# A change to a kernel

A Trainium2 kernel in Tile for eight cores. Each change is traced through the code before it is run; then its result is given, and at the end why.

## The inputs

From the reference program:

~~~python
kernel_name = 'mk_flamingo_gated_d1_seqx_r4_7cdfb2'
~~~

The reference program's inputs, by name, type and shape, before any split over the cores:

~~~text
x: bfloat16 [8, 512, 256]
ctx_512: bfloat16 [8, 512, 128]
g_xattn: bfloat16 [1]
g_ffn: bfloat16 [1]
L0_xattn_Wq: bfloat16 [256, 1024]
L0_xattn_Wk: bfloat16 [128, 1024]
L0_xattn_Wv: bfloat16 [128, 1024]
L0_xattn_Wo: bfloat16 [1024, 256]
L0_xattn_bo: bfloat16 [256]
L0_ffn_gate_w: bfloat16 [8, 256]
L0_ffn_expert_w: bfloat16 [8, 256, 256]
L0_ffn_expert_b: bfloat16 [8, 256]
~~~

## The kernel

This version passes the check below. Lines that stand in the diff are not repeated here, as marked.

~~~python
from contextlib import ExitStack
from concourse import mybir
from concourse.masks import make_identity
F32 = mybir.dt.float32
BF = mybir.dt.bfloat16
ACTF = mybir.ActivationFunctionType
ALU = mybir.AluOpType
ET = mybir.EngineType
NT = 4
# ... lines 10 to 16 stand in the diff
def kernel(tc, ins, outs):
    nc = tc.nc
# ... lines 19 to 26 stand in the diff
        c_sb = cst.tile([128, NT, 128], BF, name="c_sb")
        wqa = cst.tile([128, 2, 512], BF, name="wqa")
        wqb = cst.tile([128, 2, 512], BF, name="wqb")
        wkk = cst.tile([128, 1024], BF, name="wkk")
        wv = cst.tile([128, 1024], BF, name="wv")
        wo = cst.tile([128, 8, 256], BF, name="wo")
        ew = cst.tile([128, 2, 256], BF, name="ew")
        ewc = cst.tile([128, 2, 256], BF, name="ewc")
        wmine = cst.tile([128, 2, 256], BF, name="wmine")
        WeT = cst.tile([128, 8, 2, 256], BF, name="WeT")
        gw = cst.tile([8, 256], BF, name="gw")
        gwc = cst.tile([8, 256], BF, name="gwc")
        eb = cst.tile([128, 256], BF, name="eb")
        bo = cst.tile([128, 256], BF, name="bo")
        gg = cst.tile([128, 2], BF, name="gg")
# ... lines 42 to 47 stand in the diff
        Q0 = [cst.tile([128, 128], BF, name=f"Q0{p}") for p in range(NP)]
        KT = [cst.tile([128, 512], BF, name=f"KT{p}") for p in range(NP)]
        QT = [cst.tile([128, 384], BF, name=f"QT{p}") for p in range(NP)]
        gT = cst.tile([128, 2, 16], BF, name="gT")
        bot = cst.tile([128, 256], F32, name="bot")
        xb = cst.tile([128, NT, 256], F32, name="xb")
        rall = cst.tile([128, NT, H], F32, name="rall")
        cbbs = [cst.tile([128, 128], BF, name=f"cbb{i}") for i in range(2)]
        every = [cst.tile([128, 8, 256], BF, name=f"every{t}") for t in range(NT)]
        ys = [cst.tile([128, 256], BF, name=f"y{t}") for t in range(NT)]
        On = [cst.tile([128, H, 64], BF, name=f"On{t}") for t in range(NT)]
        ones = cst.tile([128, 1], BF, name="ones")
        okr = cst.tile([128, 2, NT * H], F32, name="okr")
        okb = cst.tile([128, 1], BF, name="okb")
        cnt = cst.tile([1, 32], BF, name="cnt")
        flags = cst.tile([1, 8, 32], BF, name="flags")
# ... lines 64 to 76 stand in the diff
        nc.sync.dma_start(out=wqb[:], in_=wqr[:, :, 512:1024])
        nc.sync.dma_start(out=ew[:], in_=ins["L0_ffn_expert_w"][0].rearrange("(h p) l -> p h l", p=128))
# ... lines 79 to 89 stand in the diff
        for _ in range(30):
            nc.tensor.matmul(warm[:], lhsT=dmy[:], rhs=dmy[:], start=True, stop=True)
        def evac(eng, dst, src):
            if eng == "A":
                nc.scalar.copy(dst, src)
            else:
# ... lines 96 to 203 stand in the diff
            q = Q0[p][rows, :] if nt == 0 else QT[p][rows, (nt - 1) * 128:nt * 128]
            s = psS.tile([128, 512], F32, name="s2", tag="s")
            nc.tensor.matmul(s[:], lhsT=q, rhs=KT[p][rows, :], start=True, stop=True)
            nm = wk.tile([128, 1], F32, name="nm2")
            l = wk.tile([128, 1], F32, name="l2")
            t = pp.tile([128, 512], BF, name="P2", tag="P")
            u = pp.tile([128, NT, 128], BF, name="PT2", tag="P")
            nc.vector.tensor_reduce(nm[:], s[:], mybir.AxisListType.X, ALU.max)
            nc.vector.tensor_scalar(nm[:], nm[:], -0.125, None, ALU.mult)
            nc.scalar.activation(t[:], s[:], ACTF.Exp, bias=nm[:], scale=0.125, accum_out=l[:])
            ps = mtile([128, NT, 128], BF, "ps")
            for m in range(NT):
                nc.tensor.transpose(ps[:, m, :], t[:, m * 128:(m + 1) * 128], ident[:])
            nc.vector.tensor_copy(u[:], ps[:])
            o = mtile([128, 64], F32, "o")
            for m in range(NT):
# ... lines 220 to 449 stand in the diff
            with tc.collective(replica_groups=[list(range(8))], shared_outs=[e[:] for e in every], sems=NT) as c2:
                for nt in range(NT):
# ... lines 452 to 465 stand in the diff
~~~

## The check

Each version is built for the chip and then run in the instruction-level simulator with its race detector on. The run must end, and the outputs must be finite and agree with the reference within bounds. A version can fail by a data race, a semaphore race, a deadlock, NaN or inf, wrong values, a read of memory that it has not written, or a refusal by the build. The simulator fills memory that was never written with NaN and refuses most reads of bytes that still belong to an earlier tile. Tile gives a tile its slot at its first write; tiles of one tag take their slots in the order in which the code first writes them, while other ready work may be reordered; a deadlock over slots is found when the kernel is built.

## Change 1, to the kernel above

~~~diff
--- before.py
+++ after.py
@@ -10,7 +10,33 @@
 H = 16
 NP = 8
 R_MIN, R_MAX = 1e-15, 1e15
-GROUPS = [(0, 2), (2, 4), (4, 6), (6, 8)]
+ACT_EXPERTS = [(7,), (7,), (7,), (4, 5, 6, 7)]
+ORDER = """
+st.3 st.1 ct st.2 ce.A st.0 K.6 ve.1 ve.0 K.1 pw.1 Ke.6.D K.7 Ke.1.A K.5 Ke.7.D pw.0 K.0 Ke.5.A
+V.1.1 xh.1 Ke.0.A K.2 xh.2 xt.1 xh.3 Ve.1.1.A xt.2 xe.1.D Ke.2.D xe.2.A xt.3 K.3 tg xe.3.A K.4 bot
+gc Ke.3.A V.3.1 Q.4.1 Ke.4.A Ve.3.1.D Q.7.1 xb.3 Qe.4.1.A Q.1.1 xh.0 Qe.7.1.A xb.2 cen.0 Q.0.1
+Qe.1.1.A Q.2.1 xb.0 Qe.0.1.A cen.1 Q.5.1 Qe.2.1.A xb.1 Q.6.1 Qe.5.1.D V.0.0 Qe.6.1.A V.2.0 Ve.0.0.D
+V.2.1 Ve.2.0.A wt S.13 Ve.2.1.D V.0.1 E.13 we xt.0 Q.3.1 Ve.0.1.D ws V.1.0 Qe.3.1.A S.8 xe.0.D
+Ve.1.0.D Q.4.0 E.8 Q.6.0 Q.0.0 Qe.4.0.D S.12 Qe.6.0.D Qe.0.0.D Q.5.0 E.12 Q.7.0 Q.1.0 Qe.5.0.D S.4
+Qe.7.0.D Qe.1.0.D Q.2.0 V.3.0 E.4 Qe.2.0.D S.0 Ve.3.0.D Q.3.0 gt E.0 AV.12 Qe.3.0.D S.5 ge AV.13 E.5
+S.1 R.1.2 AV.8 AV.0 E.1 S.2 OT.1.2 AV.4 E.2 OE.1.2.D S.3 AV.1 E.3 AV.5 R.0.0 S.6 AV.2 R.0.2 E.6
+OT.0.0 S.7 OE.0.0.D AV.3 E.7 AV.6 R.0.1 S.9 OT.0.2 E.9 AV.7 OE.0.2.D OT.0.1 S.10 R.0.3 W.0.0
+OE.0.1.A E.10 OT.0.3 W.0.1 OE.0.3.D W.0.2 W.0.3 S.11 X.0 S.14 E.11 AV.9 XS.0 XT.0 AV.10 XE.0.D E.14
+PW.0 S.15 XF.0 LG.0 R.1.0 AV.11 TR.0 E.15 F.0.0 RT.0 F.0.1 R.1.1 RE.0 S.16 CB.0 OT.1.1 E.16 S.19
+OE.1.1.D CC.0 F.0.2 FA.0.0 E.19 FA.0.1 AV.14 AV.15 FA.0.2 CT.0 S.23 CE.0 S.20 FA.0.3 E.23 F.0.3
+R.1.3 OT.1.0 FA.0.4 FB.0.7 OT.1.3 S.21 OE.1.0.D E.20 FA.0.5 W.1.0 OE.1.3.D W.1.1 FA.0.6 W.1.2 E.21
+W.1.3 BI.0 TM.0.7 X.1 S.17 Y.0 S.22 E.17 AV.16 XS.1 SD.0 XT.1 AV.20 AV.21 XE.1.D E.22 PW.1 XF.1
+AV.17 LG.1 S.18 R.2.2 TR.1 F.1.0 E.18 R.2.0 AV.22 RT.1 OT.2.2 AV.23 OE.2.2.A S.29 RE.1 R.2.3 AV.18
+E.29 AV.19 CB.1 OT.2.3 OT.2.0 S.24 OE.2.3.D CC.1 OE.2.0.A FA.1.0 S.27 E.24 W.2.0 R.2.1 F.1.1 FA.1.1
+E.27 OT.2.1 S.28 FA.1.2 F.1.2 OE.2.1.D FA.1.3 E.28 W.2.1 FA.1.4 W.2.2 W.2.3 FA.1.5 CT.1 F.1.3 CE.1
+X.2 BI.1 S.25 FB.1.7 FA.1.6 S.26 XS.2 E.25 TM.1.7 XT.2 AV.28 XE.2.D AV.29 PW.2 Y.1 E.26 LG.2 S.30
+XF.2 SD.1 AV.24 R.3.2 TR.2 AV.25 E.30 AV.26 RT.2 AV.27 S.31 R.3.0 RE.2 F.2.0 E.31 CB.2 AV.30 R.3.1
+OT.3.2 CC.2 OE.3.2.A AV.31 FA.2.0 OT.3.1 OT.3.0 R.3.3 OE.3.1.A OE.3.0.A F.2.1 FA.2.1 GD W.3.0 OT.3.3
+CT.2 FA.2.2 W.3.1 OE.3.3.A W.3.2 CE.2 FA.2.3 GM W.3.3 F.2.3 GE X.3 GS F.2.2 XS.3 FB.2.7 XT.3 XE.3.A
+XF.3 PW.3 LG.3 F.3.2 FA.2.4 TR.3 RT.3 F.3.0 FA.2.5 RE.3 BI.2 TM.2.7 GR F.3.3 F.3.1 CB.3 FA.2.6
+FB.3.4 CC.3 FA.3.0 FB.3.6 CT.3 Y.2 FB.3.7 FA.3.1 FB.3.5 SD.2 CE.3 FA.3.2 BI.3 TM.3.4 TM.3.5 FA.3.3
+TM.3.6 TM.3.7 Y.3 SD.3
+"""
 def input_shard_spec():
     c = ("core_a", "core_b", "hbm")
     return {"x": (c, None, None), "ctx_512": (c, None, None), "L0_ffn_expert_w": (c, None, None)}
@@ -19,8 +45,8 @@
     out = outs[0]
     with ExitStack() as st:
         cst = st.enter_context(tc.tile_pool(name="cst", bufs=1))
-        wk = st.enter_context(tc.tile_pool(name="wk", bufs=2))
-        pp = st.enter_context(tc.tile_pool(name="pp", bufs=4))
+        wk = st.enter_context(tc.tile_pool(name="wk", bufs=4))
+        pp = st.enter_context(tc.tile_pool(name="pp", bufs=6))
         psS = st.enter_context(tc.psum_pool(name="psS", bufs=2))
         psM = st.enter_context(tc.psum_pool(name="psM", bufs=4))
         x_sb = cst.tile([128, NT, 256], BF, name="x_sb")
@@ -42,6 +68,7 @@
         ident = cst.tile([128, 128], BF, name="ident")
         mhalf = cst.tile([128, 1], F32, name="mhalf")
         V1 = cst.tile([128, NT, H, 66], BF, name="V1")
+        junk = cst.tile([128, 1], F32, name="junk")
         tg = cst.tile([128, 2], F32, name="tg")
         cT = cst.tile([128, 512], BF, name="cT")
         xT = cst.tile([128, 2, 512], BF, name="xT")
@@ -64,13 +91,15 @@
         mn = cst.tile([1, 1], F32, name="mn")
         redo = cst.tile([1, 1], mybir.dt.int32, name="redo")
         main = st.enter_context(ExitStack())
-        main.enter_context(tc.manual_schedule(engines={ET.SP}))
-        nc.gpsimd.memset(eb[:], 0.0)
+        pro = main.enter_context(ExitStack())
+        pro.enter_context(tc.manual_schedule(engines={ET.PE, ET.Activation, ET.DVE, ET.Pool, ET.SP}))
+        nc.gpsimd.memset(mhalf[:], -0.5)
         wqr = ins["L0_xattn_Wq"].rearrange("(k p) f -> p k f", p=128)
         nc.sync.dma_start(out=x_sb[:], in_=ins["x"][0].rearrange("(t p) f -> p t f", p=128))
         nc.scalar.dma_start(out=c_sb[:], in_=ins["ctx_512"][0].rearrange("(p t) f -> p t f", t=NT))
         nc.sync.dma_start(out=wkk[:], in_=ins["L0_xattn_Wk"][:, :])
         nc.scalar.dma_start(out=wqa[:], in_=wqr[:, :, 0:512])
+        nc.scalar.activation(junk[:], mhalf[:], ACTF.Exp)
         nc.sync.dma_start(out=wv[:], in_=ins["L0_xattn_Wv"][:, :])
         nc.sync.dma_start(out=gg[:, 0:1], in_=ins["g_xattn"][:].partition_broadcast(128))
         nc.sync.dma_start(out=gg[:, 1:2], in_=ins["g_ffn"][:].partition_broadcast(128))
@@ -79,11 +108,13 @@
         nc.sync.dma_start(out=gw[:], in_=ins["L0_ffn_gate_w"][:, :])
         nc.sync.dma_start(out=bo[:], in_=ins["L0_xattn_bo"][:].partition_broadcast(128))
         nc.sync.dma_start(out=wo[:], in_=ins["L0_xattn_Wo"].rearrange("(k p) f -> p k f", p=128))
-        nc.sync.dma_start(out=eb[0:8, :], in_=ins["L0_ffn_expert_b"][:, :])
         dmy = cst.tile([128, 128], BF, name="dmy")
         nc.vector.memset(dmy[:], 0.0)
         make_identity(nc, ident[:])
-        nc.gpsimd.memset(mhalf[:], -0.5)
+        nc.gpsimd.memset(eb[:], 0.0)
+        for c in cbbs:
+            nc.gpsimd.memset(c[:], 0.0)
+        nc.sync.dma_start(out=eb[0:8, :], in_=ins["L0_ffn_expert_b"][:, :])
         nc.gpsimd.memset(ones[:], 1.0)
         nc.gpsimd.memset(V1[:, :, :, 64:66], 1.0)
         warm = psS.tile([128, 128], F32, name="warm", tag="s")
@@ -96,108 +127,243 @@
                 nc.vector.tensor_copy(dst, src)
         def mtile(shape, dt, name):
             return psM.tile(shape, dt, name=name, tag="m")
-        def ctxT(eng):
-            ps = mtile([128, 512], BF, "ps")
-            for t in range(NT):
-                nc.tensor.transpose(ps[:, t * 128:(t + 1) * 128], c_sb[:, t, :], ident[:])
-            evac(eng, cT[:], ps[:])
-        lnb = {}
+        def mtile(shape, dt, name):
+            return psM.tile(shape, dt, name=name, tag="m")
+        main.enter_context(tc.manual_schedule(engines={ET.PE, ET.Activation, ET.DVE, ET.Pool, ET.SP}))
+        cc = main.enter_context(tc.collective(replica_groups=[list(range(8))], shared_outs=[e[:] for e in every] + [flags[:], WeT[:]], sems=NT + 2))
+        def send(nt, cc=cc):
+            cc.remote_dma_broadcast_einops(every[nt][:], ys[nt][:], remote_sem=cc.sems[nt], repeat="R p f -> S p R f")
+            cc.wait_inc(cc.sems[nt], 16, acquire=[every[nt][:]])
+            nc.sync.dma_start(out=out[:, nt * 128:(nt + 1) * 128, :].rearrange("r p f -> p r f"), in_=every[nt][:])
         mvs = cst.tile([128, NT, 2], F32, name="mvs")
         ves = cst.tile([128, NT], F32, name="ves")
         rss = cst.tile([128, NT], F32, name="rss")
-        def ln1_stats(t):
-            st6 = cst.tile([128, 6], F32, name=f"st6{t}")
-            nc.vector.bn_stats(st6[:], x_sb[:, t, :])
-            nc.vector.bn_aggr(mvs[:, t, :], st6[:])
-        def ln1_rstd(a, b):
-            nc.vector.tensor_scalar(ves[:, a:b], mvs[:, a:b, 1], 1e-5, None, ALU.add)
-            nc.gpsimd.tensor_tensor(rss[:, a:b], ves[:, a:b], mhalf[:].to_broadcast([128, b - a]), ALU.pow)
-        def ln1_xh(t):
-            xh = cst.tile([128, 256], BF, name=f"xh{t}")
-            nc.vector.tensor_scalar(xh[:], x_sb[:, t, :], mvs[:, t, 0:1], rss[:, t:t + 1], ALU.subtract, ALU.mult)
-            lnb[t] = xh
-        def ln1_xt(t, eng):
-            xh = lnb[t]
-            ps = mtile([128, 2, 128], BF, "ps")
-            for k in range(2):
-                nc.tensor.transpose(ps[:, k, :], xh[:, k * 128:(k + 1) * 128], ident[:])
-            evac(eng, xT[:, :, t * 128:(t + 1) * 128], ps[:])
-        def kproj(p, eng="D"):
-            ps = mtile([128, 512], F32, "ps")
-            nc.tensor.matmul(ps[:], lhsT=wkk[:, p * 128:(p + 1) * 128], rhs=cT[:], start=True, stop=True)
-            evac(eng, KT[p][:], ps[:])
-        def qproj(p, part, eng):
-            lo, hi = (0, 128) if part == 0 else (128, 512)
-            ps = mtile([128, hi - lo], F32, "ps")
-            w = wqa if p < 4 else wqb
-            o = (p % 4) * 128
-            for k in range(2):
-                nc.tensor.matmul(ps[:], lhsT=w[:, k, o:o + 128], rhs=xT[:, k, lo:hi], start=k == 0, stop=k == 1)
-            evac(eng, (Q0 if part == 0 else QT)[p][:], ps[:])
-        def vproj(m, hf, eng):
-            ps = mtile([128, 8, 64], F32, "ps")
-            nc.tensor.matmul(ps[:], lhsT=cT[:, m * 128:(m + 1) * 128], rhs=wv[:, hf * 512:(hf + 1) * 512], start=True, stop=True)
-            evac(eng, V1[:, m, hf * 8:(hf + 1) * 8, 0:64], ps[:])
+        L = {}
+        def evac(eng, dst, src):
+            if eng == "A":
+                nc.scalar.copy(dst, src)
+            else:
+                nc.vector.tensor_copy(dst, src)
         def center(dst, src, n):
             st6 = wk.tile([128, 6], F32, name="cst6")
             mv = wk.tile([128, 2], F32, name="cmv")
             nc.vector.bn_stats(st6[0:n, :], src)
             nc.vector.bn_aggr(mv[0:n, :], st6[0:n, :])
             nc.vector.tensor_scalar(dst, src, mv[0:n, 0:1], None, ALU.subtract)
-        def wet():
-            for oh in range(2):
-                center(ewc[:, oh, :], ew[:, oh, :], 128)
-            ps = mtile([128, 2, 2, 128], BF, "ps")
+        def s_st(t):
+            st6 = cst.tile([128, 6], F32, name=f"st6{t}")
+            nc.vector.bn_stats(st6[:], x_sb[:, t, :])
+            nc.vector.bn_aggr(mvs[:, t, :], st6[:])
+        def s_ve(q):
+            a, b = (0, 1) if q == 0 else (1, NT)
+            nc.vector.tensor_scalar(ves[:, a:b], mvs[:, a:b, 1], 1e-5, None, ALU.add)
+        def s_pw(q):
+            a, b = (0, 1) if q == 0 else (1, NT)
+            nc.gpsimd.tensor_tensor(rss[:, a:b], ves[:, a:b], mhalf[:].to_broadcast([128, b - a]), ALU.pow)
+        def s_xh(t):
+            L["xh", t] = xh = cst.tile([128, 256], BF, name=f"xh{t}")
+            nc.vector.tensor_scalar(xh[:], x_sb[:, t, :], mvs[:, t, 0:1], rss[:, t:t + 1], ALU.subtract, ALU.mult)
+        def s_xt(t):
+            L["xt", t] = ps = mtile([128, 2, 128], BF, "ps")
+            for k in range(2):
+                nc.tensor.transpose(ps[:, k, :], L["xh", t][:, k * 128:(k + 1) * 128], ident[:])
+        def s_xe(t, eng):
+            evac(eng, xT[:, :, t * 128:(t + 1) * 128], L["xt", t][:])
+        def s_ct():
+            L["ct"] = ps = mtile([128, 512], BF, "ps")
+            for t in range(NT):
+                nc.tensor.transpose(ps[:, t * 128:(t + 1) * 128], c_sb[:, t, :], ident[:])
+        def s_ce(eng):
+            evac(eng, cT[:], L["ct"][:])
+        def s_K(p):
+            L["K", p] = ps = mtile([128, 512], F32, "ps")
+            nc.tensor.matmul(ps[:], lhsT=wkk[:, p * 128:(p + 1) * 128], rhs=cT[:], start=True, stop=True)
+        def s_Ke(p, eng):
+            evac(eng, KT[p][:], L["K", p][:])
+        def s_Q(p, part):
+            lo, hi = (0, 128) if part == 0 else (128, 512)
+            L["Q", p, part] = ps = mtile([128, hi - lo], F32, "ps")
+            w = wqa if p < 4 else wqb
+            o = (p % 4) * 128
+            for k in range(2):
+                nc.tensor.matmul(ps[:], lhsT=w[:, k, o:o + 128], rhs=xT[:, k, lo:hi], start=k == 0, stop=k == 1)
+        def s_Qe(p, part, eng):
+            evac(eng, (Q0 if part == 0 else QT)[p][:], L["Q", p, part][:])
+        def s_V(m, hf):
+            L["V", m, hf] = ps = mtile([128, 8, 64], F32, "ps")
+            nc.tensor.matmul(ps[:], lhsT=cT[:, m * 128:(m + 1) * 128], rhs=wv[:, hf * 512:(hf + 1) * 512], start=True, stop=True)
+        def s_Ve(m, hf, eng):
+            evac(eng, V1[:, m, hf * 8:(hf + 1) * 8, 0:64], L["V", m, hf][:])
+        def s_cen(oh):
+            center(ewc[:, oh, :], ew[:, oh, :], 128)
+        def s_wt():
+            L["wt"] = ps = mtile([128, 2, 2, 128], BF, "ps")
             for k in range(2):
                 for oh in range(2):
                     nc.tensor.transpose(ps[:, k, oh, :], ewc[:, oh, k * 128:(k + 1) * 128], ident[:])
-            evac("D", wmine[:], ps[:].rearrange("p k o l -> p k (o l)"))
+        def s_we():
+            nc.vector.tensor_copy(wmine[:], L["wt"][:].rearrange("p k o l -> p k (o l)"))
+        def s_ws():
             cc.remote_dma_broadcast_einops(WeT[:], wmine[:], remote_sem=cc.sems[NT + 1], repeat="R p k f -> S p R k f")
             cc.wait_inc(cc.sems[NT + 1], 16, acquire=[WeT[:]])
-        def gate():
+        def s_gc():
             center(gwc[:], gw[:], 8)
-            ps = mtile([128, 2, 8], BF, "ps")
+        def s_gt():
+            L["gt"] = ps = mtile([128, 2, 8], BF, "ps")
             for k in range(2):
                 nc.tensor.transpose(ps[:, k, :], gwc[:, k * 128:(k + 1) * 128], ident[0:8, 0:8])
-            evac("D", gT[:, :, 0:8], ps[:])
-            nc.vector.tensor_scalar(gT[:, :, 8:16], ps[:], -1.0, None, ALU.mult)
-        def xbias():
+        def s_ge():
+            nc.vector.tensor_copy(gT[:, :, 0:8], L["gt"][:])
+            nc.vector.tensor_scalar(gT[:, :, 8:16], L["gt"][:], -1.0, None, ALU.mult)
+        def s_tg():
+            nc.scalar.activation(tg[:], gg[:], ACTF.Tanh)
+        def s_bot():
             nc.gpsimd.tensor_scalar(bot[:], bo[:], tg[:, 0:1], None, ALU.mult)
-            for t in range(NT):
-                nc.gpsimd.tensor_tensor(xb[:, t, :], x_sb[:, t, :], bot[:], ALU.add)
-        S, P, O = {}, {}, {}
-        def scores(i):
+        def s_xb(t):
+            nc.gpsimd.tensor_tensor(xb[:, t, :], x_sb[:, t, :], bot[:], ALU.add)
+        def s_S(i):
             nt, p = divmod(i, NP)
-            s = psS.tile([128, 2, NT, 128], F32, name="s", tag="s")
+            L["S", i] = s = psS.tile([128, 2, NT, 128], F32, name="s", tag="s")
             q = Q0[p][:, :] if nt == 0 else QT[p][:, (nt - 1) * 128:nt * 128]
             for m in range(NT):
                 for a in range(2):
                     nc.tensor.matmul(s[:, a, m, :], lhsT=KT[p][a * 64:(a + 1) * 64, m * 128:(m + 1) * 128],
                                      rhs=q[a * 64:(a + 1) * 64, :], start=True, stop=True)
-            S[i] = s
-        def expo(i):
-            t = pp.tile([128, 2, NT, 128], BF, name="P", tag="P")
-            nc.scalar.activation(t[:], S.pop(i)[:], ACTF.Exp, scale=0.125)
-            P[i] = t
-        def av(i):
+        def s_E(i):
+            L["P", i] = t = pp.tile([128, 2, NT, 128], BF, name="P", tag="P")
+            nc.scalar.activation(t[:], L["S", i][:], ACTF.Exp, scale=0.125)
+        def s_AV(i):
             nt, p = divmod(i, NP)
-            g = next(k for k, (a, b) in enumerate(GROUPS) if a <= p < b)
-            p0, p1 = GROUPS[g]
-            if p == p0:
-                O[nt, g] = psM.tile([128, 4, 65], F32, name="o", tag="m")
-            o = O[nt, g]
-            t = P.pop(i)
+            if p % 2 == 0:
+                L["O", nt, p // 2] = psM.tile([128, 4, 65], F32, name="o", tag="m")
+            o = L["O", nt, p // 2]
             for a in range(2):
                 h = 2 * p + a
                 for m in range(NT):
-                    nc.tensor.matmul(o[:, h - 2 * p0, :], lhsT=t[:, a, m, :], rhs=V1[:, m, h, 0:65],
+                    nc.tensor.matmul(o[:, h % 4, :], lhsT=L["P", i][:, a, m, :], rhs=V1[:, m, h, 0:65],
                                      start=m == 0, stop=m == NT - 1)
-            if p == p1 - 1:
-                nh = 2 * (p1 - p0)
-                r = rall[:, nt, 2 * p0:2 * p1]
-                nc.vector.reciprocal(r, o[:, 0:nh, 64])
-                nc.vector.tensor_tensor(On[nt][:, 2 * p0:2 * p1, :], o[:, 0:nh, 0:64],
-                                        r.unsqueeze(2).to_broadcast([128, nh, 64]), ALU.mult)
+        def s_R(nt, g):
+            o = L["O", nt, g]
+            r = rall[:, nt, 4 * g:4 * g + 4]
+            nc.vector.reciprocal(r, o[:, :, 64])
+            nc.vector.tensor_tensor(On[nt][:, 4 * g:4 * g + 4, :], o[:, :, 0:64],
+                                    r.unsqueeze(2).to_broadcast([128, 4, 64]), ALU.mult)
+        def s_OT(nt, g):
+            if ("OT", nt) not in L:
+                L["OT", nt] = cst.tile([128, 8, 128], BF, name=f"OT{nt}")
+            L["ot", nt, g] = ps = mtile([128, 2, 128], BF, "ps")
+            for j in range(2):
+                k = 2 * g + j
+                nc.tensor.transpose(ps[:, j, :], On[nt][:, 2 * k:2 * k + 2, :], ident[:])
+        def s_OE(nt, g, eng):
+            evac(eng, L["OT", nt][:, 2 * g:2 * g + 2, :], L["ot", nt, g][:])
+        def s_W(nt, g):
+            if g == 0:
+                L["W", nt] = mtile([128, 256], F32, "wops")
+            for k in (2 * g, 2 * g + 1):
+                nc.tensor.matmul(L["W", nt][:], lhsT=L["OT", nt][:, k, :], rhs=wo[:, k, :], start=k == 0, stop=k == 7)
+        def s_X(nt):
+            L["x1b", nt] = x1b = wk.tile([128, 256], BF, name="x1b")
+            nc.vector.scalar_tensor_tensor(x1b[:], L["W", nt][:], tg[:, 0:1], xb[:, nt, :], ALU.mult, ALU.add)
+        def s_XS(nt):
+            st6 = wk.tile([128, 6], F32, name="st6b")
+            mv = wk.tile([128, 2], F32, name="mvb")
+            L["ve", nt] = ve = wk.tile([128, 1], F32, name="veb")
+            nc.vector.bn_stats(st6[:], L["x1b", nt][:])
+            nc.vector.bn_aggr(mv[:], st6[:])
+            nc.vector.tensor_scalar(ve[:], mv[:, 1:2], 1e-5, None, ALU.add)
+        def s_XF(nt):
+            L["acc", nt] = x1 = wk.tile([128, 256], F32, name="x1")
+            nc.vector.scalar_tensor_tensor(x1[:], L["W", nt][:], tg[:, 0:1], xb[:, nt, :], ALU.mult, ALU.add)
+        def s_PW(nt):
+            L["rstd", nt] = rstd = wk.tile([128, 1], F32, name="rstdb")
+            nc.gpsimd.tensor_tensor(rstd[:], L["ve", nt][:], mhalf[:], ALU.pow)
+        def s_XT(nt):
+            L["xt2", nt] = ps = mtile([128, 2, 128], BF, "ps")
+            for k in range(2):
+                nc.tensor.transpose(ps[:, k, :], L["x1b", nt][:, k * 128:(k + 1) * 128], ident[:])
+        def s_XE(nt, eng):
+            L["x2T", nt] = x2T = wk.tile([128, 2, 128], BF, name="x2T")
+            evac(eng, x2T[:], L["xt2", nt][:])
+        def s_LG(nt):
+            L["lg", nt] = lg = mtile([128, 16], F32, "lg")
+            for k in range(2):
+                nc.tensor.matmul(lg[:], lhsT=L["x2T", nt][:, k, :], rhs=gT[:, k, :], start=k == 0, stop=k == 1)
+        def s_RT(nt):
+            lg, rstd = L["lg", nt], L["rstd", nt]
+            L["lgs", nt] = lgs = wk.tile([128, 8], F32, name="lgs")
+            L["mx", nt] = mx = wk.tile([128, 8], F32, name="mx")
+            L["nm", nt] = nm = wk.tile([128, 1], F32, name="nm")
+            nc.vector.tensor_scalar(lgs[:], lg[:, 0:8], rstd[:], None, ALU.mult)
+            nc.vector.tensor_reduce(nm[:], lg[:, 8:16], mybir.AxisListType.X, ALU.min)
+            nc.vector.max(mx[:], lgs[:])
+            nc.vector.tensor_scalar(nm[:], nm[:], rstd[:], None, ALU.mult)
+        def s_TR(nt):
+            L["tr", nt] = tr = wk.tile([128, 1], F32, name="tr")
+            nc.gpsimd.tensor_tensor(tr[:], tg[:, 1:2], L["rstd", nt][:], ALU.mult)
+        def s_RE(nt):
+            L["ex", nt] = ex = wk.tile([128, 8], F32, name="ex")
+            L["se", nt] = se = wk.tile([128, 1], F32, name="se")
+            nc.scalar.activation(ex[:], L["lgs", nt][:], ACTF.Exp, bias=L["nm", nt][:], accum_out=se[:])
+        def s_CB(nt):
+            L["rs", nt] = rs = wk.tile([128, 1], F32, name="rsr")
+            L["mk", nt] = mk = wk.tile([128, 8], F32, name="mk")
+            L["cb", nt] = cb = wk.tile([128, 8], F32, name="cb")
+            nc.vector.reciprocal(rs[:], L["se", nt][:])
+            nc.vector.scalar_tensor_tensor(mk[:], L["lgs", nt][:], L["mx", nt][:, 1:2], L["ex", nt][:], ALU.is_ge, ALU.mult)
+            nc.vector.tensor_scalar(cb[:], mk[:], rs[:], L["tr", nt][:], ALU.mult, ALU.mult)
+        def s_CC(nt):
+            nc.gpsimd.tensor_scalar(cbbs[nt % 2][:, 0:8], L["mk", nt][:], L["rs", nt][:], tg[:, 1:2], ALU.mult, ALU.mult)
+        def s_CT(nt):
+            L["ct", nt] = ps = mtile([128, 128], BF, "ps")
+            nc.tensor.transpose(ps[:], cbbs[nt % 2][:], ident[:])
+        def s_CE(nt):
+            L["cbT", nt] = cbT = wk.tile([128, 128], BF, name="cbT")
+            nc.vector.tensor_copy(cbT[:], L["ct", nt][:])
+        def s_F(nt, g):
+            if nt == NT - 1 and g >= 2:
+                ps = psS.tile([128, 2, 256], F32, name="sf", tag="s")
+            else:
+                ps = mtile([128, 2, 256], F32, "ps")
+            for k in range(2):
+                nc.tensor.matmul(ps[:], lhsT=L["x2T", nt][:, k, :], rhs=WeT[:, 2 * g:2 * g + 2, k, :], start=k == 0, stop=k == 1)
+            L["f", nt, g] = ps
+        def s_FA(nt, e):
+            nxt = wk.tile([128, 256], F32, name=f"acc{e % 2}")
+            nc.vector.scalar_tensor_tensor(nxt[:], L["f", nt, e // 2][:, e % 2, :], L["cb", nt][:, e:e + 1], L["acc", nt][:],
+                                           ALU.mult, ALU.add)
+            L["acc", nt] = nxt
+        def s_FB(nt, e):
+            L["tmp", nt, e] = tmp = wk.tile([128, 256], BF, name=f"tmp{e}")
+            nc.scalar.activation(tmp[:], L["f", nt, e // 2][:, e % 2, :], ACTF.Copy, scale=L["cb", nt][:, e:e + 1])
+        def s_BI(nt):
+            L["y", nt] = yp = mtile([128, 256], F32, "yp")
+            nc.tensor.matmul(yp[:], lhsT=L["cbT", nt][:], rhs=eb[:], start=True, stop=not ACT_EXPERTS[nt])
+        def s_TM(nt, e):
+            nc.tensor.matmul(L["y", nt][:], lhsT=ident[:], rhs=L["tmp", nt, e][:], start=False, stop=e == ACT_EXPERTS[nt][-1])
+        def s_Y(nt):
+            nc.vector.tensor_tensor(ys[nt][:], L["y", nt][:], L["acc", nt][:], ALU.add)
+        def s_SD(nt):
+            send(nt)
+        def s_GD():
+            r = rall[:].rearrange("p t h -> p (t h)")
+            nc.vector.tensor_scalar(okr[:, 0, :], r, R_MIN, None, ALU.is_ge)
+            nc.vector.scalar_tensor_tensor(okr[:, 1, :], r, R_MAX, okr[:, 0, :], ALU.is_le, ALU.mult)
+            nc.vector.tensor_reduce(okb[:], okr[:, 1, :], mybir.AxisListType.X, ALU.min)
+        def s_GM():
+            L["gm"] = ps = mtile([1, 1], F32, "ps")
+            nc.tensor.matmul(ps[:], lhsT=okb[:], rhs=ones[:], start=True, stop=True)
+        def s_GE():
+            nc.vector.tensor_copy(cnt[:], L["gm"][:].to_broadcast([1, 32]))
+        def s_GS():
+            cc.remote_dma_broadcast_einops(flags[:], cnt[:], remote_sem=cc.sems[NT], repeat="R p f -> S p R f")
+            cc.wait_inc(cc.sems[NT], 16, acquire=[flags[:]])
+        def s_GR():
+            nc.vector.tensor_reduce(mn[:], flags[:], mybir.AxisListType.XY, ALU.min)
+            nc.vector.tensor_scalar(redo[:], mn[:], 127.5, None, ALU.is_lt)
+        steps = {k[2:]: f for k, f in locals().items() if k.startswith("s_")}
+        def step(name, *a):
+            steps[name](*a)
         def safe_head(nt, h):
             p, a = divmod(h, 2)
             rows = slice(a * 64, (a + 1) * 64)
@@ -220,230 +386,9 @@
                 nc.tensor.matmul(o[:], lhsT=u[:, m, :], rhs=V1[:, m, h, 0:64], start=m == 0, stop=m == NT - 1)
             nc.vector.reciprocal(l[:], l[:])
             nc.vector.tensor_scalar(On[nt][:, h, :], o[:], l[:], None, ALU.mult)
-        D = {}
-        def post_ot(nt, g):
-            if g == 0:
-                D[nt, "OT"] = wk.tile([128, 8, 128], BF, name="OT")
-            OT = D[nt, "OT"]
-            ps = mtile([128, 2, 128], BF, "ps")
-            for j in range(2):
-                k = 2 * g + j
-                nc.tensor.transpose(ps[:, j, :], On[nt][:, 2 * k:2 * k + 2, :], ident[:])
-            evac("D", OT[:, 2 * g:2 * g + 2, :], ps[:])
-        def post_wo(nt, k0, k1):
-            OT = D[nt, "OT"]
-            if k0 == 0:
-                D[nt, "wo"] = mtile([128, 256], F32, "wops")
-            ps = D[nt, "wo"]
-            for k in range(k0, k1):
-                nc.tensor.matmul(ps[:], lhsT=OT[:, k, :], rhs=wo[:, k, :], start=k == 0, stop=k == 7)
-        def post_x1(nt):
-            ps = D[nt, "wo"]
-            x1 = wk.tile([128, 256], F32, name="x1")
-            x1b = wk.tile([128, 256], BF, name="x1b")
-            nc.vector.scalar_tensor_tensor(x1b[:], ps[:], tg[:, 0:1], xb[:, nt, :], ALU.mult, ALU.add)
-            st6 = wk.tile([128, 6], F32, name="st6b")
-            mv = wk.tile([128, 2], F32, name="mvb")
-            rstd = wk.tile([128, 1], F32, name="rstdb")
-            ve = wk.tile([128, 1], F32, name="veb")
-            nc.vector.bn_stats(st6[:], x1b[:])
-            nc.vector.bn_aggr(mv[:], st6[:])
-            nc.vector.tensor_scalar(ve[:], mv[:, 1:2], 1e-5, None, ALU.add)
-            nc.gpsimd.tensor_tensor(rstd[:], ve[:], mhalf[:], ALU.pow)
-            nc.vector.scalar_tensor_tensor(x1[:], ps[:], tg[:, 0:1], xb[:, nt, :], ALU.mult, ALU.add)
-            D[nt, "x1"], D[nt, "x1b"], D[nt, "rstd"] = x1, x1b, rstd
-        def post_xt(nt, eng="D"):
-            x1b = D[nt, "x1b"]
-            ps = mtile([128, 2, 128], BF, "ps")
-            for k in range(2):
-                nc.tensor.transpose(ps[:, k, :], x1b[:, k * 128:(k + 1) * 128], ident[:])
-            x2T = wk.tile([128, 2, 128], BF, name="x2T")
-            evac(eng, x2T[:], ps[:])
-            D[nt, "x2T"] = x2T
-        def post_logits(nt):
-            x2T = D[nt, "x2T"]
-            lg = mtile([128, 16], F32, "lg")
-            for k in range(2):
-                nc.tensor.matmul(lg[:], lhsT=x2T[:, k, :], rhs=gT[:, k, :], start=k == 0, stop=k == 1)
-            lgs = wk.tile([128, 8], F32, name="lgs")
-            mx = wk.tile([128, 8], F32, name="mx")
-            nm = wk.tile([128, 1], F32, name="nm")
-            ex = wk.tile([128, 8], F32, name="ex")
-            se = wk.tile([128, 1], F32, name="se")
-            tr = wk.tile([128, 1], F32, name="tr")
-            rstd = D[nt, "rstd"]
-            nc.vector.tensor_scalar(lgs[:], lg[:, 0:8], rstd[:], None, ALU.mult)
-            nc.vector.tensor_reduce(nm[:], lg[:, 8:16], mybir.AxisListType.X, ALU.min)
-            nc.vector.max(mx[:], lgs[:])
-            nc.vector.tensor_scalar(nm[:], nm[:], rstd[:], None, ALU.mult)
-            nc.gpsimd.tensor_tensor(tr[:], tg[:, 1:2], rstd[:], ALU.mult)
-            D[nt, "r"] = lgs, mx, nm, ex, se, tr
-        def post_rexp(nt):
-            lgs, mx, nm, ex, se, tr = D[nt, "r"]
-            nc.scalar.activation(ex[:], lgs[:], ACTF.Exp, bias=nm[:], accum_out=se[:])
-        def post_comb(nt):
-            lgs, mx, nm, ex, se, tr = D[nt, "r"]
-            rs = wk.tile([128, 1], F32, name="rsr")
-            mk = wk.tile([128, 8], F32, name="mk")
-            cb = wk.tile([128, 8], F32, name="cb")
-            nc.vector.reciprocal(rs[:], se[:])
-            nc.vector.scalar_tensor_tensor(mk[:], lgs[:], mx[:, 1:2], ex[:], ALU.is_ge, ALU.mult)
-            nc.vector.tensor_scalar(cb[:], mk[:], rs[:], tr[:], ALU.mult, ALU.mult)
-            nc.gpsimd.tensor_scalar(cbbs[nt % 2][:, 0:8], mk[:], rs[:], tg[:, 1:2], ALU.mult, ALU.mult)
-            D[nt, "cb"] = cb
-            D[nt, "acc"] = D[nt, "x1"]
-        def post_cbt(nt):
-            ps = mtile([128, 128], BF, "ps")
-            nc.tensor.transpose(ps[:], cbbs[nt % 2][:], ident[:])
-            cbT = wk.tile([128, 128], BF, name="cbT")
-            evac("D", cbT[:], ps[:])
-            D[nt, "cbT"] = cbT
-        def post_bias(nt):
-            ps = mtile([128, 256], F32, "ps")
-            nc.tensor.matmul(ps[:], lhsT=D[nt, "cbT"][:], rhs=eb[:], start=True, stop=True)
-            nc.vector.tensor_tensor(ys[nt][:], ps[:], D[nt, "acc"][:], ALU.add)
-        def post_ffn_mm(nt, g):
-            x2T = D[nt, "x2T"]
-            ps = mtile([128, 2, 256], F32, "ps")
-            for k in range(2):
-                nc.tensor.matmul(ps[:], lhsT=x2T[:, k, :], rhs=WeT[:, 2 * g:2 * g + 2, k, :], start=k == 0, stop=k == 1)
-            D[nt, "f", g] = ps
-        def post_ffn_acc(nt, g):
-            ps, cb, acc = D[nt, "f", g], D[nt, "cb"], D[nt, "acc"]
-            for j in range(2):
-                e = 2 * g + j
-                nxt = wk.tile([128, 256], F32, name="acc")
-                nc.vector.scalar_tensor_tensor(nxt[:], ps[:, j, :], cb[:, e:e + 1], acc[:], ALU.mult, ALU.add)
-                acc = nxt
-            D[nt, "acc"] = acc
-        def post_ffn(nt, g):
-            post_ffn_mm(nt, g)
-            post_ffn_acc(nt, g)
-        def tail_ffn_mm(nt, q):
-            x2T = D[nt, "x2T"]
-            ps = psS.tile([128, 4, 256], F32, name="sf", tag="s")
-            for g in (2 * q, 2 * q + 1):
-                for k in range(2):
-                    nc.tensor.matmul(ps[:, 2 * (g % 2):2 * (g % 2) + 2, :], lhsT=x2T[:, k, :], rhs=WeT[:, 2 * g:2 * g + 2, k, :],
-                                     start=k == 0, stop=k == 1)
-            D[nt, "t", q] = ps
-        def tail_combine(nt):
-            cb, acc = D[nt, "cb"], D[nt, "acc"]
-            yp = mtile([128, 256], F32, "yp")
-            for j in range(4):
-                tmp = wk.tile([128, 256], BF, name=f"tmp{j}")
-                nc.scalar.activation(tmp[:], D[nt, "t", 1][:, j, :], ACTF.Copy, scale=cb[:, 4 + j:5 + j])
-                nxt = wk.tile([128, 256], F32, name="acc")
-                nc.vector.scalar_tensor_tensor(nxt[:], D[nt, "t", 0][:, j, :], cb[:, j:j + 1], acc[:], ALU.mult, ALU.add)
-                acc = nxt
-                if j == 0:
-                    post_cbt(nt)
-                nc.tensor.matmul(yp[:], lhsT=ident[:], rhs=tmp[:], start=j == 0, stop=False)
-            nc.tensor.matmul(yp[:], lhsT=D[nt, "cbT"][:], rhs=eb[:], start=False, stop=True)
-            nc.vector.tensor_tensor(ys[nt][:], yp[:], acc[:], ALU.add)
-        cc = main.enter_context(tc.collective(replica_groups=[list(range(8))], shared_outs=[e[:] for e in every] + [flags[:], WeT[:]], sems=NT + 2))
-        def guard_send():
-            r = rall[:].rearrange("p t h -> p (t h)")
-            nc.vector.tensor_scalar(okr[:, 0, :], r, R_MIN, None, ALU.is_ge)
-            nc.vector.scalar_tensor_tensor(okr[:, 1, :], r, R_MAX, okr[:, 0, :], ALU.is_le, ALU.mult)
-            nc.vector.tensor_reduce(okb[:], okr[:, 1, :], mybir.AxisListType.X, ALU.min)
-            ps = mtile([1, 1], F32, "ps")
-            nc.tensor.matmul(ps[:], lhsT=okb[:], rhs=ones[:], start=True, stop=True)
-            nc.vector.tensor_copy(cnt[:], ps[:].to_broadcast([1, 32]))
-            cc.remote_dma_broadcast_einops(flags[:], cnt[:], remote_sem=cc.sems[NT], repeat="R p f -> S p R f")
-            cc.wait_inc(cc.sems[NT], 16, acquire=[flags[:]])
-        def guard_recv():
-            nc.vector.tensor_reduce(mn[:], flags[:], mybir.AxisListType.XY, ALU.min)
-            nc.vector.tensor_scalar(redo[:], mn[:], 127.5, None, ALU.is_lt)
-        def send(nt, cc=cc, sem=0):
-            cc.remote_dma_broadcast_einops(every[nt][:], ys[nt][:], remote_sem=cc.sems[nt], repeat="R p f -> S p R f")
-            cc.wait_inc(cc.sems[nt], 16, acquire=[every[nt][:]])
-            nc.sync.dma_start(out=out[:, nt * 128:(nt + 1) * 128, :].rearrange("r p f -> p r f"), in_=every[nt][:])
-        fa = {i: [] for i in range(24)}
-        fb = {i: [] for i in range(24)}
-        def a_(i, f, *a):
-            fa[i].append((f, a))
-        def b_(i, f, *a):
-            fb[i].append((f, a))
-        a_(0, gate)
-        for p in range(NP):
-            a_(p // 2, qproj, p, 1, "A")
-        b_(1, xbias)
-        for nt in range(NT):
-            j = 4 * nt
-            last = nt == NT - 1
-            for g in range(4):
-                a_(j + g + 1, post_ot, nt, g)
-            a_(j + 3, post_wo, nt, 0, 4)
-            a_(j + 4, post_wo, nt, 4, 8)
-            a_(j + 4, post_x1, nt)
-            b_(j + 4, post_xt, nt, "A" if last else "D")
-            if last:
-                b_(j + 4, guard_send)
-            a_(j + 5, post_logits, nt)
-            a_(j + 5, post_rexp, nt)
-            if last:
-                a_(j + 5, tail_ffn_mm, nt, 0)
-                a_(j + 5, tail_ffn_mm, nt, 1)
-                a_(j + 5, post_comb, nt)
-                a_(j + 5, tail_combine, nt)
-                a_(j + 5, guard_recv)
-                a_(j + 5, send, nt)
-                continue
-            b_(j + 5, post_ffn_mm, nt, 0)
-            a_(j + 6, post_comb, nt)
-            a_(j + 6, post_ffn_acc, nt, 0)
-            a_(j + 6, post_ffn, nt, 1)
-            b_(j + 6, post_cbt, nt)
-            b_(j + 6, post_ffn, nt, 2)
-            a_(j + 7, post_ffn, nt, 3)
-            b_(j + 7, post_bias, nt)
-            b_(j + 7, send, nt)
-        ln1_stats(0)
-        ln1_rstd(0, 1)
-        ctxT("A")
-        kproj(0, "A")
-        ln1_xh(0)
-        ln1_xt(0, "D")
-        qproj(0, 0, "D")
-        scores(0)
-        expo(0)
-        kproj(1, "D")
-        qproj(1, 0, "D")
-        scores(1)
-        expo(1)
-        for t in range(1, NT):
-            ln1_stats(t)
-        ln1_rstd(1, NT)
-        for m in range(NT):
-            vproj(m, 0, "DA"[m % 2])
-        for p in (2, 3):
-            kproj(p, "D")
-            qproj(p, 0, "D")
-        for t in range(1, NT):
-            ln1_xh(t)
-            ln1_xt(t, "DAA"[t - 1])
-        wet()
-        for c in cbbs:
-            nc.gpsimd.memset(c[:], 0.0)
-        nc.scalar.activation(tg[:], gg[:], ACTF.Tanh)
-        for p in (4, 5, 6, 7):
-            kproj(p, "DA"[p % 2])
-            qproj(p, 0, "D")
-        for m in range(NT):
-            vproj(m, 1, "DA"[m % 2])
-        for k in range(18):
-            for i in (2 * k + 2, 2 * k + 3):
-                if i < 32:
-                    scores(i)
-                    expo(i)
-            for f, a in fa[k]:
-                f(*a)
-            for i in (2 * k, 2 * k + 1):
-                if i < 32:
-                    av(i)
-            for f, a in fb[k]:
-                f(*a)
+        for tok in ORDER.split():
+            name, *a = tok.split(".")
+            step(name, *[int(v) if v.isdigit() else v for v in a])
         main.close()
         flag = nc.values_load(redo[:], min_val=0, max_val=1)
         with tc.If(flag > 0):
@@ -452,14 +397,21 @@
                     for h in range(H):
                         safe_head(nt, h)
                     for g in range(4):
-                        post_ot(nt, g)
-                    post_wo(nt, 0, 8)
-                    post_x1(nt)
-                    post_xt(nt)
-                    post_logits(nt)
-                    post_rexp(nt)
-                    tail_ffn_mm(nt, 0)
-                    tail_ffn_mm(nt, 1)
-                    post_comb(nt)
-                    tail_combine(nt)
+                        step("OT", nt, g)
+                        step("OE", nt, g, "D")
+                    for g in range(4):
+                        step("W", nt, g)
+                    for k in ("X", "XS", "XF", "PW", "XT", "XE", "LG", "RT", "TR", "RE", "CB", "CC", "CT", "CE"):
+                        step(k, nt, *(["D"] if k == "XE" else []))
+                    for g in range(4):
+                        step("F", nt, g)
+                    for e in range(8):
+                        if e not in ACT_EXPERTS[nt]:
+                            step("FA", nt, e)
+                        else:
+                            step("FB", nt, e)
+                    step("BI", nt)
+                    for e in ACT_EXPERTS[nt]:
+                        step("TM", nt, e)
+                    step("Y", nt)
                     send(nt, c2)
~~~

### Trace

1. Hunks in order.
 - Constants: `GROUPS` becomes `ACT_EXPERTS` and an `ORDER` string of step tokens.
 - Pools: `wk` 2→4, `pp` 4→6; PSUM pools keep 2 and 4.
 - New tile `junk`; `mhalf` memset first; an early Exp into `junk`.
 - `manual_schedule` grows from SP to five engines, entered once in `pro` and once in `main`; the `eb` and `cbbs` memsets and the `eb` load move.
 - Helpers become `s_*` steps. `OT` moves to `cst`, `acc` splits into tags `acc0`/`acc1`, and expert 7 goes through ACT and PE.
 - The loop now walks `ORDER`; the redo branch calls the same steps.

2. Prologue writers. `nc.gpsimd.memset(mhalf[:], -0.5)` precedes `nc.scalar.activation(junk[:], mhalf[:], ACTF.Exp)`, so the read is initialised; `junk` has no reader. The memset of `eb` precedes the DMA into `eb[0:8, :]` in program order, a tracked overlap. `cbbs` are zeroed before any `CC` writes columns 0:8, so `CT` reads 128 written columns.

3. Dispatch. `locals().items()` is the outer iterable, so it sees kernel locals. `Ke.6.D` gives (6, "D"), and `tg` gives no arguments. Keys `"ct"` and `("ct", nt)` differ. The duplicate `mtile` and `evac` are equivalent to the first ones.

4. Does PSUM tag "m" ever need a fifth live tile? With fixed engine orders, that could be a cycle. Counting live tiles at first writes:
 - `ct` 1, then 0 after `ce`; K.6, K.1 2; `xt.1` 3 (K.2, V.1.1, xt.1); `Q.4.1` 3 (K.4, V.3.1, Q.4.1).
 - `V.1.0` 3 (xt.0, Q.3.1, V.1.0); `Q.0.0` 3; `AV.12` 3 (Q.3.0, gt, O12).
 - `AV.4` 4 (O10, O00, ot12, O02); `OE.1.2` then frees one.
 - `AV.10` 4 (O10, W0, xt2, O11); `CT.0` 4 (F01, F02, O13, ct); `OT.1.3` 4 (F02, F03, ot10, ot13).
 - `AV.20` 4 (W1, O20, xt2, O22); `OT.2.0` 4 (F10, O21, ot23, ot20); `F.1.2` 4 (W2, F11, ot21, F12).
 - `AV.28` 4 (W2, y1, xt2, O32); `OT.3.0` 4 (F20, O33, ot31, ot30); `CT.2` 4 (F21, W3, ot33, ct).
 - `XT.3` 4 (W3, F23, F22, xt); `F.3.1` 4 (F23, F30, y2, F31); `CT.3` 4 (F30, y2, F31, ct), after `FA.2.6` freed F23.
 The maximum is 4, the pool size. Every wait points to an earlier token.

5. Tag "s", two slots of 4096 bytes. `S.23 S.20 E.23 S.21 E.20 E.21`: two live. `S.17 S.22 E.17 E.22 S.18`: two. `S.24 S.27 E.24 E.27 S.28`: two. `S.25 S.26 E.25 E.26 S.30`: two. `F.3.2` and `F.3.3` come after `E.31` and take two. PSUM totals 4 + 4 = 8 banks.

6. Tag "P", six slots. The peak is at `E.17`: tiles 16, 19, 23, 20, 21 are pending, and 17 makes six; `AV.16` follows. At `E.25` there are 29, 24, 27, 28, 25, five. With the old four this would have jammed; with `bufs=6` it closes.

7. Do producers precede readers? `Ke.5` and `Qe.5.1` precede `S.13`. All second-half V evacuations, the last `Ve.0.1`, precede `AV.12`; `Ve.3.0` precedes `AV.8`. `xe.1`, `xe.2`, `xe.3` precede `Q.4.1`; `xe.0` precedes `Q.4.0`. `pw.0` precedes `xh.0`; `tg` precedes `bot`, then the `xb`. `ge` precedes `LG.0`, and `ws` precedes `F.0.0`. Even AV precedes odd within each pair. All 16 `R` tokens precede `GD`. `OE.1.0` precedes `W.1.0`, `OE.3.3` precedes `W.3.3`. All hold.

8. Accumulation. In `s_AV`, each head runs m=0..3 contiguously before the next head's `start` in the bank; the Trainium skill's PSUM page says a start clears bits over the bank, not data, so finished heads survive. `W` and `y` stay open across other matmuls, but each owns its bank. For nt=0, `BI` has `start=True, stop=False` and `TM.0.7` stops. For nt=3, TM runs 4, 5, 6, 7, after all four `FB.3`. FA covers 0..6 for nt 0..2 and 0..3 for nt 3: each expert is added once.

9. Bank conflict: `FB.0.7` on ACT and `FA.0.6` on DVE both read the bank of F03. The skill's PSUM page says even two reads collide. No line overlaps them by hand; both access one tile, and Tile serializes a same-bank pair of different engines within a tensor. Program order fixes FB first; FA.6 comes later, so no cycle arises. For nt=3 the banks of g=2 and g=3 are read only by ACT.

10. `wk` reuse: in `ORDER`, per-nt tags (`x1`, `lgs`, `cb`, `x2T`, `mk`) get four allocations over four slots. `acc0` and `acc1` are chained, with at most two live per nt. `cbbs[0]` is rewritten at `CC.2` after `CT.0`, a tracked dependency across engines. GpSimd operands (`bot`, `xb`, `rstd`, `tr`, `cbbs`) are all in SBUF.

11. Communication: `ws` uses semaphore 5, `GS` 4, `SD.t` t; each is raised once per core's broadcast and waited once for 16. On every core the order is ws, SD.0, SD.1, GS, SD.2, SD.3, with send before wait, so no cross-core cycle. `GR` follows `GS`.

12. Redo branch: `L["OT", nt]` exists and is fully rewritten by four `OE`. Four `F` take four m slots (two m and two s for nt 3); FA and FB read them before `BI` asks for one. `XE` gets "D". All arguments match.

13. Is the nested `manual_schedule` legal? `pro` is not closed before the second entry, and both name the same five engines. No printed line rejects this; `main.close()` unwinds in reverse. The builder's rule is left out.

14. The riskiest access is the four-slot PSUM rotation, closed by `FA.2.6` placing a free where step 4 needs it; next is the shared read of F03, closed by Tile's bank tracking. No certain fault was found; the nested schedule is the residue. The forecast is a pass.

Verdict before the run: it passes the check (chance of passing: 77 in 100).

### Result

The version passed the check.

## Why change 1 passed

A near version deadlocked:

~~~text
concourse.bass_interp.DeadlockException: Deadlock detected!
Tile P_942 (needed by I-943, InstActivation from kernel.py::234) is waiting for a slot of tag 'P' (without tag= or offset=, a tile's tag is its name) of pool 'pp' (bufs=4); all of that tag's slots are held by P_836, P_854, P_901, P_928.
Tile s_961 (needed by I-962, InstMatmult from kernel.py::230) is waiting for a slot of tag 's' (without tag= or offset=, a tile's tag is its name) of pool 'psS' (bufs=2); all of that tag's slots are held by s_918, s_951.
If the tiles on a line above must be live at the same time, raise bufs= for their tag or give some of them another tag.
[cut]
~~~

From that version to this one:

~~~diff
--- before.py
+++ after.py
@@ -46,6 +46,6 @@
     with ExitStack() as st:
         cst = st.enter_context(tc.tile_pool(name="cst", bufs=1))
-        wk = st.enter_context(tc.tile_pool(name="wk", bufs=2))
-        pp = st.enter_context(tc.tile_pool(name="pp", bufs=4))
+        wk = st.enter_context(tc.tile_pool(name="wk", bufs=4))
+        pp = st.enter_context(tc.tile_pool(name="pp", bufs=6))
         psS = st.enter_context(tc.psum_pool(name="psS", bufs=2))
         psM = st.enter_context(tc.psum_pool(name="psM", bufs=4))
~~~

The weakest place is the rotation of tag 'P' around `E.21 W.1.3 BI.0 TM.0.7 X.1 S.17 Y.0 S.22 E.17 AV.16`, spread over `ORDER`. `s_E` takes a P slot on the scalar engine and `s_AV` gives it back on TensorE. `manual_schedule` names `ET.PE` and `ET.Activation`, so each engine keeps the written order.

Counting live tiles: after `E.20` they are 16, 19, 23, 20, and `E.21` asks for a fifth. With `bufs=4` it needs `AV.16`. On TensorE, `AV.16` stands behind `S.22`. `S.22` needs an 's' slot while 21 and 17 hold both, and 21 is given back only by `E.21`. That closes a cycle.

The message matches: P_942, needed by an InstActivation, lacks a slot with all four held, and s_961, needed by an InstMatmult, lacks one with s_918 and s_951 holding both. Likely P_942 is `E.21`, s_961 is `S.22`, and the holders are P of 16, 19, 23, 20 and s of 21, 17; the message does not name tokens.

`pp` with `bufs=6` gives `E.21` a slot, and even `E.17`, the sixth live tile. The near version also had `wk` at 2; the printed part of the message does not mention it, and `wk` alone was not run.

The deciding rule: all slots of the tag are held, and the release sits behind an instruction that itself waits on the starved engine.

On a chip. No chip run of this version is shown, and a pass in the simulator leaves that open.

The trace in hindsight. Step 6 decided it: six live P tiles at `E.17` against six slots, and five at `E.25`; both recount correctly, as do the peaks of four in step 4. Its remark that four slots "would have jammed" was right, but the trace did not follow the cycle through `S.22`, the two 's' slots and `AV.16`; the near version's message shows the shortages of 'P' and 's', and `ORDER` gives the rest. By hand count five slots would get past that spot, not run. Step 13 rested on a guess about nested `manual_schedule`; the pass settles that the builder accepts it. Step 9 leaned on Tile's bank tracking for F03, and the run reported no conflict there.

To carry over. When a change fixes the instruction order of several engines, count the live tiles of each pool tag at every allocation, and for each shortage check whether the release sits behind an instruction that itself waits on the starved engine.
